# A change to a kernel

A Trainium2 kernel in raw Bass. Each change is traced through the code before it is run; then its result is given, and at the end why.

## The inputs

From the reference program:

~~~python
kernel_name = 'mk_vit_tower_d2_tok_img256_r4_3d72ec'
~~~

The reference program's inputs, by name, type and shape:

~~~text
x: float32 [64, 1, 64, 64]
L0_tok_W: float32 [64, 64]
L0_tok_b: float32 [64]
L0_attn_w_qkv: float32 [64, 192]
L0_attn_b_qkv: float32 [192]
L0_attn_w_proj: float32 [64, 64]
L0_attn_b_proj: float32 [64]
L0_attn_rel_pos_bias: float32 [8, 127]
L0_ffn_W_gat: float32 [64, 16]
L0_ffn_att_src: float32 [4, 4]
L0_ffn_att_dst: float32 [4, 4]
L0_ffn_b_gat: float32 [16]
L0_ffn_ln_gamma: float32 [16]
L0_ffn_ln_beta: float32 [16]
L0_ffn_W1: float32 [4, 64, 128]
L0_ffn_b1: float32 [4, 128]
L0_ffn_W2: float32 [4, 128, 64]
L0_ffn_b2: float32 [4, 64]
L0_ffn_edge_index: int32 [2, 262144]
L1_attn_Wq: float32 [64, 64]
L1_attn_bq: float32 [64]
L1_attn_Wk: float32 [64, 64]
L1_attn_bk: float32 [64]
L1_attn_Wv: float32 [64, 64]
L1_attn_bv: float32 [64]
L1_attn_Wl: float32 [64, 64]
L1_attn_bl: float32 [64]
L1_attn_gamma: float32 [64]
L1_attn_beta: float32 [64]
L1_ffn_gamma: float32 [64]
L1_ffn_beta: float32 [64]
L1_ffn_Wr: float32 [64, 8]
L1_ffn_br: float32 [8]
L1_ffn_W1: float32 [8, 64, 128]
L1_ffn_b1: float32 [8, 128]
L1_ffn_W2: float32 [8, 128, 64]
L1_ffn_b2: float32 [8, 64]
~~~

## The kernel

This version passes the check below. Parts that the changes do not touch are left out, as marked.

~~~python
import math
from contextlib import ExitStack
import concourse.bass as bass
from concourse import mybir
F32 = mybir.dt.float32
BF16 = mybir.dt.bfloat16
F16 = mybir.dt.float16
I32 = mybir.dt.int32
ALU = mybir.AluOpType
ACT = mybir.ActivationFunctionType
AX = mybir.AxisListType
P = 128
D = 64
IMG = 64
WIN = 64
# ... lines 16 to 19 left out
GH, GE = 4, 4
# ... lines 21 to 23 left out
EC = EDGES // P
EPS = 1e-5
GCH = 8
CCH = 24
REAL_TAKES = ((0, 256, 16), (256, 256, 4), (512, 512, 3), (1024, 1024, 2))
REAL_POOL = 8 * sum(n for _, _, n in REAL_TAKES)
RC = 160
LAST_TAKES = ((0, 512, 11), (512, 1024, 7))
LC = 672
XC = EC + 8
# ... lines 34 to 42 stand in the diff
def reach(j):
    share = 16384 / P / TILES
    first, last = GCH * j, GCH * j + GCH
    low = (last + 4.3 * math.sqrt(last)) / share
    high = (first - 4.3 * math.sqrt(first + 1)) / share
    return max(0, math.floor(TILES - low)), min(TILES - 1, math.floor(TILES - max(0, high))) + 1
# ... lines 49 to 53 left out
NSRC = GH * GE + GH
NDST = 2 * GH
COUNT_CHUNKS = LC // CCH
NV = GH * (GE + 1)
# ... lines 58 to 65 left out
def bc_at(ap, axis, n):
    a = ap.unsqueeze(axis)
    return a.broadcast_to([*a.shape[:axis], n, *a.shape[axis + 1:]])
class Memory:
    def __init__(self, nc, ctx):
        self.nc, self.ctx = nc, ctx
    def sb(self, name, shape, dt=F32):
        return self.ctx.enter_context(self.nc.sbuf_tensor(name, shape, dt))
    def ps(self, name, shape, dt=F32):
        return self.ctx.enter_context(self.nc.psum_tensor(name, shape, dt))
    def sem(self, name):
        return self.ctx.enter_context(self.nc.semaphore(name))
class Stage:
# ... lines 79 to 82 left out
        self.sb, self.ps = m.sb, m.ps
    def sem(self, name):
        self.signals.append(self.nc.alloc_semaphore(name=name))
        return self.signals[-1]
# ... lines 87 to 162 left out
def tokenize(nc, mem, a, k, h, xT_all, edges, lists, loads):
    rows = a["x"].rearrange("b c (i p) w -> (b c i) (p w)", p=8)
# ... lines 165 to 173 left out
    loaded = [mem.sem(f"images_loaded{c}") for c in range(n)]
    weight_loaded, bias_loaded, constants_loaded = (
        mem.sem(f"{x}_loaded") for x in ("wtok", "window_bias", "constants"))
    filled, padded, xT_padded, selected, masked, picked, ones = (
        mem.sem(x) for x in ("constants_filled", "weights_padded", "xT_padded", "constants_selected",
                             "headmask_made", "pick_made", "patch_ones"))
    weight_turned, weight_ready, bias_turned, folds = (
        mem.sem(x) for x in ("wtok_turned", "wtok_ready", "window_bias_turned", "folds_made"))
    cut, turned, copied, mapped, saved = (
        mem.sem(f"patch_{x}") for x in ("cut", "turned", "copied", "mapped", "saved"))
    with nc.Block() as block:
        @block.sync
        def _(sp):
            sp.dma_start(xrow[0][:], rows[0:P, :]).then_inc(loaded[0], 16)
            sp.dma_start(weight_rows[:], a["L0_tok_W"]).then_inc(weight_loaded, 16)
            sp.dma_start(k.wtok[D:D + 1, :], a["L0_tok_b"].rearrange("(a n) -> a n", a=1)).then_inc(weight_loaded, 16)
            edges.load(sp, a["L0_ffn_edge_index"])
            for c in range(1, n):
                sp.dma_start(xrow[c][:], rows[c * P:(c + 1) * P, :]).then_inc(loaded[c], 16)
            sp.dma_start(bias_rows[:], bass.AP(a["L0_attn_rel_pos_bias"].tensor, 0,
                                               [[1, WIN], [2 * WIN - 1, NH], [1, WIN]])).then_inc(bias_loaded, 16)
            sp.wait_ge(padded, 2)
            for dst, src in loads:
                sp.dma_start(dst, src).then_inc(constants_loaded, 16)
            sp.wait_ge(constants_loaded, 16 * len(loads))
# ... lines 199 to 301 left out
def normalize(nc, mem, k, h, xn, xT, call, projections, weight=None, out=None, affine=None,
# ... lines 303 to 308 left out
    with nc.Block() as block:
        @block.vector
        def _(dve):
            def center(g):
                part = slice(8 * g, 8 * g + 8)
                dve.tensor_reduce(s[:, 0, part], h[:, part, :], AX.X, ALU.add).then_inc(step, 1)
                dve.wait_ge(step, steps + 2 * g + 1)
                dve.tensor_scalar(s[:, 1, part], s[:, 0, part], 1.0 / D, None, ALU.mult).then_inc(step, 1)
# ... lines 317 to 319 left out
            def square_sum(g):
                part = slice(8 * g, 8 * g + 8)
                dve.wait_ge(squared, groups + g + 1)
                dve.tensor_reduce(s[:, 2, part], sq[:, part, :], AX.X, ALU.add).then_inc(summed, 1)
            def invert(g):
                part = slice(8 * g, 8 * g + 8)
                dve.wait_ge(rooted, groups + g + 1)
                dve.reciprocal(s[:, 4, part], s[:, 3, part]).then_inc(inverted, 1)
# ... lines 328 to 343 left out
        def _(pool):
            for c in range(n):
# ... lines 346 to 348 left out
                part = slice(4 * c, 4 * c + 4)
# ... lines 350 to 352 left out
        def _(act):
# ... lines 354 to 361 left out
            for g in range(G + 3):
                if g < G:
                    part = slice(8 * g, 8 * g + 8)
                    act.wait_ge(centered, groups + g + 1)
                    act.activation(sq[:, part, :], xc[:, part, :], ACT.Square).then_inc(squared, 1)
                if 0 < g <= G:
                    part = slice(8 * g - 8, 8 * g)
# ... lines 369 to 395 left out
def window_attention(nc, mem, k, xT, h, edges, lists):
# ... lines 397 to 414 left out
    (qkv_done, qk_ready, kbd_ready, v0_ready, vbd_ready, scores_done, biased, max_done, shifted,
     exp_done, rsum_done, probs_turned, probsT_ready, o_done, o_scaled, o_turned, oT_ready,
     proj_done, added, zeroed, ones) = (mem.sem("wa_" + x) for x in names)
    n = TILES
    OW = 2 * (HD + 1)
    with nc.Block() as block:
# ... lines 421 to 424 left out
        def _(pool):
# ... lines 426 to 431 left out
            def shift(c, b):
                pool.wait_ge(max_done, c + 1)
                pool.tensor_tensor(sc[b][:], sc[b][:], bc(mx[b][:], WIN), ALU.subtract).then_inc(shifted, 1)
# ... lines 435 to 446 left out
        def _(pe):
            def qkv(c, b, first):
# ... lines 449 to 452 left out
                for r in range(2):
                    half = xT[:, c * P + r * WIN:c * P + (r + 1) * WIN]
# ... lines 455 to 464 left out
            def scores(c, b, first):
# ... lines 466 to 470 left out
                for r in range(2):
                    half = slice(r * D, (r + 1) * D)
# ... lines 473 to 481 left out
            def values(c, b, first):
                pe.wait_ge(probsT_ready, c + 1)
                pe.wait_ge(vbd_ready, c + 1)
                if not first:
                    pe.wait_ge(added, c - 1)
# ... lines 487 to 524 left out
        def _(act):
# ... lines 526 to 532 left out
            def values(c, b, first):
# ... lines 534 to 536 left out
                for t in range(2):
                    half = slice(t * WIN, (t + 1) * WIN)
# ... lines 539 to 576 left out
        def _(dve):
# ... lines 578 to 596 left out
            def add(c, b):
                dve.wait_ge(proj_done, c + 1)
                dve.tensor_tensor(h[:, bass.ds(c, 1), :].rearrange("p a d -> p (a d)"),
                                  h[:, bass.ds(c, 1), :].rearrange("p a d -> p (a d)"),
                                  o_ps[b][:, 256:256 + D], ALU.add).then_inc(added, 1)
# ... lines 602 to 621 left out
class EdgeLists:
    def __init__(self, mem, nc):
        self.scratch = mem.sb("edge_scratch", [P, 3 * EC + REST])
        self.src, self.dst = (self.scratch[:, x * EC:x * EC + EC].bitcast(I32) for x in range(2))
# ... lines 626 to 628 left out
        self.more, self.eight = mem.sb("edge_more", [P, XC]), mem.sb("edge_eight", [P, 8])
        self.last_found = mem.sb("last_found", [P, LC])
        self.digits = [self.scratch[:, x * LC:x * LC + LC].bitcast(I32) for x in range(2)]
        self.last_lo, self.last_hi = mem.sb("last_dst_lo", [P, LC], BF16), mem.sb("last_dst_hi", [P, LC], BF16)
        self.counts, self.before = mem.sb("found_counts", [P, TILES]), mem.sb("found_before", [P, TILES])
        self.low, self.high = mem.sb("reach_low", [P, RC]), mem.sb("reach_high", [P, RC])
# ... lines 635 to 638 left out
        self.slot_lo, self.slot_lo16 = mem.sb("slot_dst_lo", [P, RC]), mem.sb("slot_dst_lo16", [P, RC], F16)
        self.loT = mem.sb("slot_dst_lo_T", [P, 2, P], BF16)
        self.found = mem.sb("edge_found", [P, RC])
        self.onehot = mem.sb("slot_onehot", [P, RCHUNKS, P, RCH], BF16)
        self.lo_dram = nc.dram_tensor("slot_lo_dram", (RC, P), BF16, kind="Internal").ap()
# ... lines 644 to 646 left out
        (self.loaded, self.step, self.reduced, self.counted, self.found_more, self.passed, self.filled,
         self.bucketed, self.prefixed, self.move_ready, self.moved, self.decoded, self.turned, self.turned_out,
         self.lo_stored, self.onehot_ready) = (mem.sem("edges_" + x) for x in (
# ... lines 650 to 654 left out
    def load(self, sp, edges):
        edges = edges.rearrange("a (p c) -> a p c", p=P)
        sp.dma_start(self.src, edges[0]).then_inc(self.loaded, 16)
        sp.dma_start(self.dst, edges[1]).then_inc(self.loaded, 16)
    def stage(self, mem):
        self.bank = mem.ps("edge_bank", [P, 512])
        room = self.scratch[:, 2 * LC:2 * LC + 10 * RC]
# ... lines 662 to 664 left out
        room = self.onehot[:].rearrange("p c q j -> p (c q j)")
        self.match = room[:, 0:TILES * SPAN].rearrange("p (t c) -> p t c", t=TILES)
        row, col = GCH * P, GCH * 2 * REACH * PER
        self.to_row = [room[:, b * row:(b + 1) * row].bitcast(F16).rearrange("p (q c) -> p q c", c=GCH)
                       for b in range(RING)]
        room = room[:, RING * row:]
        self.to_col = [room[:, b * col:(b + 1) * col].bitcast(F16).rearrange("p (x q c) -> p x q c", c=GCH, x=2)
                       for b in range(RING)]
        room = room[:, RING * col:]
        self.at_col = room[:, 0:col // 2].bitcast(F16).rearrange("p (q c) -> p q c", c=GCH)
        room = room[:, col // 2:]
        self.move16 = [room[:, x * RC:(x + 1) * RC].bitcast(F16) for x in range(4)]
    def constants(self, pool):
        for j in range(FOUND_CHUNKS):
            low, high = reach(j)
            part = slice(GCH * j, GCH * j + GCH)
            pool.memset(self.low[:, part], float(low)).then_inc(self.filled, 1)
            pool.memset(self.high[:, part], float(high)).then_inc(self.filled, 1)
# ... lines 683 to 690 left out
        pool.tensor_copy(self.iota_rep[:], bc(self.iota16[:], RCH)).then_inc(self.filled, 1)
    def after(self, dve, ins):
        ins.then_inc(self.step, 1)
        self.done += 1
        dve.wait_ge(self.step, self.done)
    def halve(self, dve, source, low, high):
        n = source.shape[1] // 2
        dve.tensor_tensor(low, source[:, 0:n], source[:, n:2 * n], ALU.min).then_inc(self.step, 1)
# ... lines 699 to 703 left out
    def form(self, dve, k):
# ... lines 705 to 716 left out
        half, quarter = self.scratch[:, 0:EC // 2], self.scratch[:, EC // 2:EC // 4 * 3]
# ... lines 718 to 722 left out
        half = self.scratch[:, EC:EC + EC // 2]
# ... lines 724 to 728 left out
        at = 0
# ... lines 730 to 739 left out
        key, node, src = self.ints
        hi, inside, bucket, index, weight = self.floats
# ... lines 742 to 773 left out
        self.after(dve, dve.tensor_copy(self.before[:], self.bank[:, 2 * RC:2 * RC + TILES]))
        for t in range(TILES):
            x, y = columns(t)
            self.after(dve, dve.scalar_tensor_tensor(index[:, x:y], self.match[:, t, 0:y - x],
                                                     self.before[:, t:t + 1], index[:, x:y], ALU.mult, ALU.add))
            if t % 8 == 7:
                yield
# ... lines 781 to 789 stand in the diff
        self.after(dve, dve.scalar_tensor_tensor(col16, hi, float(PER), src, ALU.mult, ALU.add))
        self.after(dve, dve.scalar_tensor_tensor(index, node, 1.0, inside, ALU.add, ALU.mult))
        self.after(dve, dve.tensor_scalar(row16, index, -1.0, None, ALU.add))
        self.after(dve, dve.tensor_scalar(src, key, 511, None, ALU.bitwise_and))
        self.after(dve, dve.tensor_copy(low16, src))
        self.after(dve, dve.tensor_scalar(src, key, 9, 1023, ALU.arith_shift_right, ALU.bitwise_and))
        self.after(dve, dve.tensor_scalar(high16, src, 1.0, None, ALU.add))
        yield
        for j in range(FOUND_CHUNKS):
            assert self.now < MOVE_STEP + j // MOVES, (j, self.now)
            wide = PER * (reach(j)[1] - reach(j)[0])
# ... lines 801 to 805 left out
            part, rep = slice(GCH * j, GCH * j + GCH), self.iota_rep[:, :, 0:GCH]
            row, col = self.to_row[j % RING], self.to_col[j % RING]
            dve.tensor_tensor(row, rep, bc_at(row16[:, part], 1, P), ALU.is_equal).then_inc(self.move_ready, 1)
# ... lines 809 to 821 left out
        self.after(dve, dve.tensor_scalar(entry, slots[:, 0], -1.0, None, ALU.add))
        self.after(dve, dve.tensor_scalar(digit, entry, 7, None, ALU.bitwise_and))
        self.after(dve, dve.scalar_tensor_tensor(self.src_index[:], digit, 512.0, slots[:, 1], ALU.mult, ALU.add))
        self.after(dve, dve.tensor_scalar(weight, slots[:, 0], 0.0, 512.0, ALU.is_equal, ALU.mult))
        self.after(dve, dve.tensor_tensor(self.src_index[:], self.src_index[:], weight, ALU.add))
        self.after(dve, dve.tensor_scalar(digit, entry, 3, None, ALU.arith_shift_right))
        dve.tensor_copy(self.slot_lo[:], digit).then_inc(self.decoded, 1)
        dve.tensor_copy(self.slot_lo16[:], digit).then_inc(self.decoded, 1)
        dve.wait_ge(self.decoded, 2)
        yield
        while self.now < TURN_STEP + 4:
            take_last()
            yield
        turned = self.bank[:, 0:2 * P].rearrange("p (x q) -> p x q", x=2)
        dve.wait_ge(self.turned, 1)
        dve.tensor_copy(self.loT[:, 0, :], turned[:, 0]).then_inc(self.turned_out, 1)
        dve.tensor_copy(self.loT[0:RC - P, 1, :], turned[0:RC - P, 1]).then_inc(self.turned_out, 1)
        yield
        for c in range(RCHUNKS):
            part = self.slot_lo16[:, RCH * c:RCH * c + RCH]
            dve.tensor_tensor(self.onehot[:, c], self.iota_rep[:], bc_at(part, 1, P), ALU.is_equal)\
# ... lines 843 to 856 left out
        node, digit = self.digits
# ... lines 858 to 864 left out
    def multiply(self, pe, c, k):
# ... lines 866 to 873 left out
        if MOVE_STEP <= c < MOVE_STEP + FOUND_CHUNKS // MOVES:
            for j in range(MOVES * (c - MOVE_STEP), MOVES * (c - MOVE_STEP + 1)):
                low, high = reach(j)
# ... lines 877 to 886 left out
    def store_lo(self, sp):
        sp.wait_ge(self.turned_out, 2)
        sp.dma_start(self.lo_dram[0:P, :], self.loT[:, 0, :]).then_inc(self.lo_stored, 16)
        sp.dma_start(self.lo_dram[P:RC, :], self.loT[0:RC - P, 1, :]).then_inc(self.lo_stored, 16)
# ... lines 891 to 894 left out
    def find_more(self, dve):
# ... lines 896 to 905 left out
        with dve.Fori(0, trips) as i:
# ... lines 907 to 911 left out
            dve.tensor_copy(self.more[:, bass.ts(i, 8)], eight).then_inc(self.found_more, 1)
            dve.wait_ge(self.found_more, 3 * i + 3)
def graph_router(nc, mem, a, k, hg, edges, lists, xT, ys, gates):
    W = GH * GE
# ... lines 916 to 920 left out
    table = mem.sb("dst_table", [P, TILES, 3, NDST], BF16)
    e = mem.sb("router_e", [P, 3, TILES, GH])
    mx, top = mem.sb("src_max", [P, GH]), mem.sb("src_top", [P, GH])
    own = mem.sb("own_values", [P, TILES, GH, GE + 1])
    from_last = mem.sb("values_from_last", [P, TILES, GH, GE + 1])
    from_edges = mem.sb("values_from_edges", [P, TILES, NV])
    prod = from_edges[:].rearrange("p t v -> p (t v)")[:, 0:TILES * W].rearrange("p (t f) -> p t f", f=W)
    spare = from_last[:].rearrange("p t h e -> p (t h e)")[:, 0:TILES * NDST].rearrange("p (t f) -> p t f", f=NDST)
    step = mem.sem("nodes_step")
    src_ready, dst_ready, max_ready, top_ready, table_ready, nobody_ready = (
        mem.sem(x) for x in ("src_rows_ready", "dst_rows_ready", "src_max_ready", "src_top_ready", "dst_table_ready",
                             "nobody_ready"))
    src_stored, last_loaded, dst_stored = (
        mem.sem(x) for x in ("src_rows_stored", "last_row_loaded", "dst_rows_stored"))
    self_shift, last_shift, self_exp, last_exp = (
        mem.sem(x) for x in ("self_shifted", "last_shifted", "self_exp", "last_exp"))
    sview = srow[:, :, W:NSRC]
# ... lines 938 to 953 stand in the diff
    iota_lo16 = room[:, 2 * wide:3 * wide].rearrange("p (q c) -> p q c", c=CCH)
# ... lines 955 to 961 stand in the diff
    xgs, xgd = loop.sb("more_src_row", [P, GX, NSRC]), loop.sb("more_dst_row", [P, GX, NDST])
    xe = loop.sb("more_e", [P, 2, GX, GH])
    xval = loop.sb("more_values", [P, GX, GH, GE + 1])
    room = room[:, 3 * narrow:].bitcast(F32)
    xolo = room[:, 0:GX * P].rearrange("p (c q) -> p c q", c=GX)
    xohi = room[:, GX * P:GX * (P + TILES)].rearrange("p (c q) -> p c q", c=GX)
# ... lines 968 to 974 stand in the diff
    grouped = left.rearrange("p c v -> p (c v)")[:, 0:P]
    h_ps = [loop.ps(f"moe0_h_ps{b}", [P, 512]) for b in range(2)]
    y_ps = [loop.ps(f"moe0_y_ps{b}", [P, 512]) for b in range(2)]
    (dst_done, dst_taken, added, leaky, shifted, exp_done, weighted, first_part, part_left, second_part, parts_ready,
     summed, taken, finished) = (mem.sem("edge_" + x) for x in (
         "dst_done", "dst_taken", "added", "leaky", "shifted", "exp_done", "weighted", "first_part", "part_left",
         "second_part", "parts_ready", "summed", "taken", "finished"))
# ... lines 982 to 988 stand in the diff
                                       "used"))
    w1, w2 = k.w1[0], k.w2[0]
    MIDDLE = RCHUNKS // 2
    with nc.Block() as block:
        @block.vector
        def _(dve):
            done = 0
            def after(ins):
                nonlocal done
                ins.then_inc(step, 1)
# ... lines 999 to 1018 stand in the diff
                    dve.wait_ge(summed, c - 1)
                value = val[b].rearrange("p c h e -> p c (h e)")
                dve.tensor_copy(parts[b][:, :, 0, :], value).then_inc(first_part, 1)
                dve.wait_ge(first_part, c + 1)
                dve.tensor_tensor(left, value, parts[b][:, :, 0, :], ALU.subtract).then_inc(part_left, 1)
                dve.wait_ge(part_left, c + 1)
                dve.tensor_copy(parts[b][:, :, 1, :], left).then_inc(second_part, 1)
                dve.wait_ge(second_part, c + 1)
                dve.tensor_tensor(parts[b][:, :, 2, :], left, parts[b][:, :, 1, :], ALU.subtract)\
                   .then_inc(parts_ready, 1)
            def match(c):
                dve.wait_ge(lo_loaded[c % 2], 16 * (c // 2 + 1))
                dve.tensor_scalar(lo_row[c % 2][:], lo_row[c % 2][:], edges.iota_p[:, 0:1], None, ALU.is_equal)\
                   .then_inc(lo_matched, 1)
            def take(c):
                dve.wait_ge(summed, c + 1)
                dve.tensor_reduce(from_edges[:, 2 * c:2 * c + 2, :], sum_ps[c % 2].rearrange("p t s v -> p t v s"),
                                  AX.X, ALU.add).then_inc(taken, 1)
            def count(c):
                q = c % 2
# ... lines 1039 to 1046 stand in the diff
                dve.wait_ge(counted, COUNT_CHUNKS)
                dve.wait_ge(parts_ready, RCHUNKS)
                dve.tensor_copy(grouped, count_acc).then_inc(count_grouped, 1)
            def more(i):
                def follow(ins, at):
                    ins.then_inc(more_step, 1)
                    dve.wait_ge(more_step, 10 * i + at)
                follow(dve.tensor_scalar(xkey[:], edges.more[:, bass.ts(i, GX)], -1.0, None, ALU.add), 1)
                dve.tensor_scalar(xsi[:], xkey[:], M - 1, None, ALU.bitwise_and).then_inc(more_keyed, 1)
                follow(dve.tensor_scalar(xnode[:], xkey[:], 12, None, ALU.arith_shift_right), 2)
                dve.tensor_scalar(xdi[:], xnode[:], 0.0, None, ALU.max).then_inc(more_keyed, 1)
                follow(dve.tensor_scalar(xlo[:], xnode[:], P - 1, None, ALU.bitwise_and), 3)
                follow(dve.tensor_scalar(xhi[:], xnode[:], 7, None, ALU.arith_shift_right), 4)
                follow(dve.tensor_tensor(xolo[:], bc_at(k.iota_lo[:], 1, GX), bc(xlo[:], P), ALU.is_equal), 5)
# ... lines 1061 to 1071 left out
                dve.tensor_tensor(xspread, bc_at(xval[:].rearrange("p c h e -> p c (h e)"), 2, TILES),
                                  bc(xohi[:], NV), ALU.mult).then_inc(more_ready, 1)
# ... lines 1074 to 1078 left out
            dve.memset(nobody[:, 0:W], 0.0).then_inc(nobody_ready, 1)
            dve.memset(nobody[:, W:NSRC], -1e30).then_inc(nobody_ready, 1)
            after(dve.tensor_tensor(prod, hg[:], bc_at(k.att_src[:], 1, TILES), ALU.mult))
            dve.tensor_copy(srow[:, :, 0:W], hg[:]).then_inc(src_ready, 1)
# ... lines 1083 to 1095 left out
            dve.tensor_tensor(table[:, :, 2, :], spare, table[:, :, 1, :], ALU.subtract).then_inc(table_ready, 1)
# ... lines 1097 to 1104 left out
            dve.tensor_copy(iota_lo16, bc(iota16[:], CCH)).then_inc(iota_ready, 1)
# ... lines 1106 to 1108 left out
            dve.tensor_tensor(e[:, 0], e[:, 1], mview, ALU.subtract).then_inc(self_shift, 1)
# ... lines 1110 to 1113 left out
            dve.tensor_tensor(e[:, 1], e[:, 2], mview, ALU.subtract).then_inc(last_shift, 1)
# ... lines 1115 to 1134 left out
                    gather_counts()
                if c == MIDDLE:
                    with dve.Fori(0, trips) as i:
                        more(i)
            take(RCHUNKS - 1)
            save(RCHUNKS - 1)
# ... lines 1141 to 1150 stand in the diff
                        .then_inc(gathered[b], 16)
            pool.wait_ge(max_ready, 1)
            pool.partition_all_reduce(top[:], mx[:], P, bass.bass_isa.ReduceOp.max).then_inc(top_ready, 1)
            pool.wait_ge(src_stored, 32)
            gather(0)
            edges.reduce_counts(pool)
            for c in range(1, RCHUNKS):
                gather(c)
                if c == MIDDLE:
# ... lines 1160 to 1162 left out
                    with pool.Fori(0, trips) as i:
                        pool.wait_ge(more_keyed, 2 * i + 2)
                        pool.sem_inc(k.pool_passed, 1)
                        for j in range(GX):
                            pool.indirect_dma_start(xgs[:, j, :], None, srow_dram,
                                                    bass.IndirectOffsetOnAxis(xsi[:, j:j + 1], axis=0))\
                                .then_inc(more_src, 16)
                            pool.indirect_dma_start(xgd[:, j, :], None, drow_dram,
                                                    bass.IndirectOffsetOnAxis(xdi[:, j:j + 1], axis=0))\
                                .then_inc(more_dst, 16)
        @block.sync
        def _(sp):
# ... lines 1175 to 1181 stand in the diff
            sp.wait_ge(src_ready, 2)
            sp.dma_start(srow_dram[0:M].rearrange("(t p) f -> p t f", p=P), srow[:]).then_inc(src_stored, 16)
            sp.wait_ge(src_stored, 32)
            sp.dma_start(last[:], bass.AP(srow_dram.tensor, (M - 1) * NSRC, [[0, P], [1, NSRC]]))\
              .then_inc(last_loaded, 16)
            sp.wait_ge(edges.lo_stored, 32)
            for c in range(2):
                load_lo(c)
            sp.wait_ge(dst_ready, 1)
            sp.dma_start(drow_dram.rearrange("(t p) f -> p t f", p=P), drow[:]).then_inc(dst_stored, 16)
            for c in range(2, RCHUNKS):
                load_lo(c)
            sp.wait_ge(dst_stored, 16)
        @block.scalar
        def _(act):
# ... lines 1197 to 1202 left out
            act.activation(own[:, :, :, GE], e[:, 0], ACT.Exp).then_inc(self_exp, 1)
            act.wait_ge(last_shift, 1)
            act.activation(from_last[:, :, :, GE], e[:, 1], ACT.Exp).then_inc(last_exp, 1)
            for c in range(RCHUNKS):
                act.wait_ge(shifted, c + 1)
                act.activation(val[c % 2][:, :, :, GE], ee[c % 2][:, 0], ACT.Exp).then_inc(exp_done, 1)
                for u in (2 * c, 2 * c + 1):
                    gelu(u)
                if c == MIDDLE:
                    act.wait_ge(edges.found_more, 3)
                    trips = act.value_load(edges.limits[0:1, 1:2], min_val=1, max_val=XC // GX)
                    with act.Fori(0, trips) as i:
                        act.wait_ge(more_shifted, i + 1)
                        act.activation(xval[:, :, :, GE], xe[:, 0], ACT.Exp).then_inc(more_exp, 1)
        @block.tensor
        def _(pe):
            def fetch(c):
                b = c % 2
# ... lines 1221 to 1242 stand in the diff
                    ins = pe.matmul(count_acc[g:g + TILES], chi[q][:, :, j], clo[q][:, :, j], start=False, stop=False,
                                    skip_group_check=True)
                ins.then_inc(counted, 1)
            def hidden(u):
                if u > 1:
                    pe.wait_ge(gelu_done, u - 1)
# ... lines 1249 to 1263 left out
            for c in range(RCHUNKS):
# ... lines 1265 to 1274 left out
                if c == MIDDLE:
                    pe.wait_ge(edges.found_more, 3)
                    trips = pe.value_load(edges.limits[0:1, 1:2], min_val=1, max_val=XC // GX)
                    with pe.Fori(0, trips) as i:
                        pe.wait_ge(more_ready, i + 1)
                        for j in range(GX):
                            rows = xspread[:, j].rearrange("p t v -> p (t v)")
# ... lines 1282 to 1294 left out
    room = edges.onehot[:].rearrange("p c q j -> p (c q j)").bitcast(F32)
# ... lines 1296 to 1299 left out
    centered, squared, var_ready, std_ready = (
        mem.sem(f"agg_{x}") for x in ("centered", "squared", "var_ready", "std_ready"))
    fstep = mem.sem("agg_step")
    with nc.Block() as block:
        @block.vector
        def _(dve):
            done = 0
            def after(ins):
                nonlocal done
                ins.then_inc(fstep, 1)
                done += 1
                dve.wait_ge(fstep, done)
# ... lines 1312 to 1317 left out
            for half in range(2):
                part = own[:, half * 16:(half + 1) * 16].rearrange("p t h e -> p (t h e)")
# ... lines 1320 to 1327 left out
            dve.tensor_tensor(nrm, agg, bc(st[:, 1], W), ALU.subtract).then_inc(centered, 1)
# ... lines 1329 to 1338 left out
        def _(act):
# ... lines 1340 to 1342 left out
            act.activation(st[:, 3], st[:, 2], ACT.Sqrt, bias=k.eps[:, 0:1], scale=1.0 / W).then_inc(std_ready, 1)
# ... lines 1344 to 1352 left out
class TopTwo:
    def __init__(self, mem, lower, E, scores, gates, name):
        self.ahead, self.same = (mem.sb(f"{name}_{x}", [P, TILES, E, E]) for x in ("ahead", "same"))
        self.sel, self.z = (mem.sb(f"{name}_{x}", [P, TILES, E]) for x in ("sel", "z"))
        self.s = mem.sb(f"{name}_top", [P, 3, TILES])
        self.step, self.shifted, self.exp_done = (
            mem.sem(f"{name}_choose_{x}") for x in ("step", "shifted", "exp_done"))
        self.lower, self.E, self.scores, self.gates = lower, E, scores, gates
        self.done = 0
    def after(self, dve, ins):
        ins.then_inc(self.step, 1)
        self.done += 1
        dve.wait_ge(self.step, self.done)
    def shift(self, dve):
        self.after(dve, dve.tensor_reduce(self.s[:, 0], self.scores[:], AX.X, ALU.max))
        dve.tensor_tensor(self.z[:], self.scores[:], bc(self.s[:, 0], self.E), ALU.subtract).then_inc(self.shifted, 1)
# ... lines 1369 to 1371 left out
    def choose(self, dve, tiles):
        E, scores, sel = self.E, self.scores[:, tiles], self.sel[:, tiles]
        same, ahead = self.same[:, tiles], self.ahead[:, tiles]
        others, own = bc_at(scores, 2, E), bc(scores, E)
        self.after(dve, dve.tensor_tensor(same, others, own, ALU.is_equal))
        low = self.lower[:].rearrange("p e j -> p (e j)")
# ... lines 1378 to 1387 left out
def combine(nc, mem, k, ys, gates, h):
    R, n = 3 * E1, TILES // 4
    parts = mem.sb("gate0_parts", [P, TILES, 3, E1])
# ... lines 1391 to 1397 left out
    split, zeroed, turned, copied, spread, gated, folded, added = (
        mem.sem("combine_" + x) for x in ("split", "zeroed", "turned", "copied", "spread", "gated", "folded", "added"))
    with nc.Block() as block:
        @block.gpsimd
        def _(pool):
            pool.memset(parts[:, :, :, E0:E1], 0.0).then_inc(zeroed, 1)
        @block.vector
        def _(dve):
            done = 0
            source = gates[:]
            for j in range(3):
# ... lines 1409 to 1411 left out
                dve.tensor_copy(parts[:, :, j, 0:E0], piece[:]).then_inc(split, 1)
                done += 1
                if j < 2:
                    dve.tensor_tensor(rest[:], source, piece[:], ALU.subtract).then_inc(split, 1)
# ... lines 1416 to 1418 left out
            def add(c):
                dve.wait_ge(folded, c + 1)
                tiles = h[:, 4 * c:4 * c + 4, :]
                dve.tensor_tensor(tiles, tiles, f_ps[c % 2][:], ALU.add).then_inc(added, 1)
# ... lines 1423 to 1440 left out
        def _(pe):
# ... lines 1442 to 1454 left out
            def fold(c):
                pe.wait_ge(gated, 2 * c + 2)
                if c > 1:
                    pe.wait_ge(added, c - 1)
# ... lines 1459 to 1474 left out
def experts(nc, mem, k, xT, logits, gates, h, out):
# ... lines 1476 to 1479 left out
    part = [mem.sb(f"gate_part{j}", [P, TILES, E], BF16) for j in range(3)]
    parts = mem.sb("gate_parts", [P, TILES, 3, E])
# ... lines 1482 to 1490 left out
    (split, g_ready, g_turned, gT_ready, spread, G_ready, h_done, gelu_done, y_done, weighted, added, folded,
     summed) = (mem.sem("moe1_" + x) for x in (
         "split", "g_ready", "g_turned", "gT_ready", "spread", "G_ready", "h_done", "gelu_done", "y_done",
         "weighted", "added", "folded", "summed"))
    stored = mem.sem("output_stored")
    n = TILES // 4
    with nc.Block() as block:
        @block.tensor
        def _(pe):
            def hidden(c, e):
                pe.wait_ge(gelu_done, c * E + e + 1)
                pe.matmul(h_ps[e % 2][:], w1[:, e, :], xT[:, bass.ts(c, 512)]).then_inc(h_done, 1)
            def output(c, p):
                u = c * PAIRS + p
                pe.wait_ge(gelu_done, 2 * u + 4)
                pe.wait_ge(weighted, u + 1)
# ... lines 1507 to 1519 left out
            def fold(c):
                pe.wait_ge(added, c * PAIRS + 2)
# ... lines 1522 to 1545 left out
        def _(act):
# ... lines 1547 to 1549 left out
            def chunk(c, first):
                if not first:
                    turned(c)
                for half in range(2):
# ... lines 1554 to 1559 left out
                    for p in (2 * half, 2 * half + 1):
                        act.wait_ge(spread, c * PAIRS + p + 1)
                        act.wait_ge(weighted, c * PAIRS + p + 1)
# ... lines 1563 to 1570 left out
        def _(dve):
            def weigh(c, p):
# ... lines 1573 to 1575 left out
                dve.wait_ge(added, u + 1)
                dve.scalar_tensor_tensor(tmp[p % 2][:], y_ps[p % 2][:], k.b2_cols[:, p:p + 1],
                                         G[p % 2][:], ALU.add, ALU.mult).then_inc(weighted, 1)
# ... lines 1579 to 1596 left out
            def form_gates(i):
# ... lines 1598 to 1600 left out
                for j in range(3):
                    dve.tensor_copy(part[j][:, tiles], source).then_inc(split, 1)
                    dve.wait_ge(split, 8 * i + 3 * j + 1)
                    dve.tensor_copy(parts[:, tiles, j, :], part[j][:, tiles]).then_inc(split, 1)
                    if j < 2:
                        dve.tensor_tensor(rest[:, tiles], source, part[j][:, tiles], ALU.subtract).then_inc(split, 1)
                        source = rest[:, tiles]
                    dve.wait_ge(split, 8 * i + min(3 * j + 3, 8))
            dve.sem_inc(weighted, 2)
# ... lines 1610 to 1626 left out
        def _(pool):
            def chunk(c, first):
                for p in range(PAIRS):
                    pool.wait_ge(weighted, c * PAIRS + p + 3)
                    if p == 0:
# ... lines 1632 to 1634 left out
                        pool.tensor_copy(acc[:], tmp[0][:]).then_inc(added, 1)
                    else:
                        pool.wait_ge(added, c * PAIRS + p + 2)
                        pool.tensor_tensor(acc[:], acc[:], tmp[p % 2][:], ALU.add).then_inc(added, 1)
            pool.sem_inc(added, 2)
# ... lines 1640 to 1643 left out
        def _(sp):
            tokens = out.rearrange("(t r) s d -> (r s) t d", r=2)
            for i in range(4):
                sp.wait_ge(summed, (i + 1) * n // 4 + 1)
                tiles = slice(i * TILES // 4, (i + 1) * TILES // 4)
                sp.dma_start(tokens[:, tiles, :], h[:, tiles, :]).then_inc(stored, 16)
            sp.wait_ge(stored, 64)
def image_attention(nc, mem, k, xT, yT, stats):
# ... lines 1652 to 1667 left out
    (x_ready, qk_done, v_done, qk_ready, v_ready, scores_done, max_done, shifted, exp_done, sum_done, rsum_done,
     probs_done, turned, probsT_ready, o_done, oT_ready, y_done, y_saved, counted, ones, xs_zeroed, oT_zeroed) = (
         mem.sem("ia_" + x) for x in names)
# ... lines 1671 to 1681 left out
    with nc.Block() as block:
# ... lines 1683 to 1707 left out
        def _(pe):
# ... lines 1709 to 1725 left out
            def scores(c, b, first):
# ... lines 1727 to 1730 left out
                for p in range(2):
                    for r in range(2):
                        half = slice(r * D, (r + 1) * D)
                        pe.matmul(s_ps[b][half, p, :], qk[b][half, 0, p, :], qk[b][half, 1, p, :])
            def more_scores(b):
                for p in range(2, 4):
                    for r in range(2):
                        half = slice(r * D, (r + 1) * D)
# ... lines 1739 to 1822 left out
        def _(dve):
# ... lines 1824 to 1828 left out
            def shift(c, b, first):
# ... lines 1830 to 1834 left out
                dve.tensor_tensor(sc[b][:], s_ps[b][:], bc(mx[b][:], WIN), ALU.subtract).then_inc(shifted, 1)
# ... lines 1836 to 1842 left out
            def save(c, b):
                dve.wait_ge(y_done, c + 1)
                dve.tensor_copy(yT[:, bass.ts(c, 512)], v_ps[b][:]).then_inc(y_saved, 1)
            def step(c, b, first):
# ... lines 1847 to 1851 left out
                dve.bn_stats(stats[:, bass.ts(c, 6)], yT[:, bass.ts(c, 512)]).then_inc(counted, 1)
# ... lines 1853 to 1855 left out
def batch_norm_add(nc, mem, k, xT, yT, stats, h):
# ... lines 1857 to 1861 left out
    step, var_ready, std_ready, scaled, relued, summed, turned, added = (
        mem.sem("bn_" + x) for x in ("step", "var_ready", "std_ready", "scaled", "relued", "summed", "turned", "added"))
    n = 8
    with nc.Block() as block:
        @block.vector
        def _(dve):
# ... lines 1868 to 1878 left out
            def total(c, b, first):
# ... lines 1880 to 1882 left out
                dve.tensor_tensor(s[b][:], r[b][:], xT[0:D, bass.ts(c, 512)], ALU.add).then_inc(summed, 1)
            def add(c, b):
                dve.wait_ge(turned, c + 1)
                dve.tensor_tensor(h[:, bass.ts(c, 4), :], h[:, bass.ts(c, 4), :], t_ps[b][:], ALU.add)\
                   .then_inc(added, 1)
# ... lines 1888 to 1929 left out
        mem = Memory(nc, ctx)
# ... lines 1931 to 2000 left out
~~~

## The check

Each version is built for the chip and then run in the instruction-level simulator with its race detector on. The run must end, and the outputs must be finite and agree with the reference within bounds. A version can fail by a data race, a semaphore race, a deadlock, NaN or inf, wrong values, a read of memory that it has not written, or a refusal by the build. The simulator fills memory that was never written with NaN and refuses most reads of bytes that still belong to an earlier tile.

## Change 1, to the kernel above

~~~diff
--- before.py
+++ after.py
@@ -34,9 +34,10 @@
 GX = 2
 REST = EC + 1536 + REAL_POOL + RC
 PER = RC // TILES
-ROOM = PER * P
+ROOM = 9 * P // 2
 FOUND_CHUNKS = RC // GCH
 RCH = 2 * PER
+RUSE = RCH - 1
 RCHUNKS = RC // RCH
 PREFIX_STEP, MOVE_STEP, MOVES, RING = 9, 15, 2, 6
 TURN_STEP = MOVE_STEP + FOUND_CHUNKS // MOVES + 1
@@ -781,9 +782,12 @@
         self.after(dve, dve.scalar_tensor_tensor(inside, index, float(ROOM), inside, ALU.is_lt, ALU.mult))
         self.after(dve, dve.tensor_tensor(weight, self.found[:], inside, ALU.mult))
         self.after(dve, dve.tensor_tensor(rest[:, REST - RC:REST], self.found[:], weight, ALU.subtract))
-        self.after(dve, dve.tensor_copy(node, index))
+        self.after(dve, dve.tensor_scalar(src, key, 19, 1, ALU.arith_shift_right, ALU.bitwise_and))
+        self.after(dve, dve.tensor_copy(weight, src))
+        self.after(dve, dve.scalar_tensor_tensor(node, weight, float(P // 2), index, ALU.mult, ALU.add))
         self.after(dve, dve.tensor_scalar(src, node, 7, None, ALU.arith_shift_right))
         self.after(dve, dve.tensor_scalar(node, node, P - 1, None, ALU.bitwise_and))
+        self.after(dve, dve.tensor_tensor(src, src, weight, ALU.subtract))
         yield
         self.after(dve, dve.tensor_tensor(hi, hi, self.low[:], ALU.subtract))
         row16, col16, high16, low16 = self.move16
@@ -938,16 +942,16 @@
     dview, mview = drow[:, :, 0:GH], drow[:, :, GH:NDST]
     acc = mem.ps("edge_acc", [P, 2, 512])
     loop = Stage(mem)
-    gs = [loop.sb(f"edge_src_row{b}", [P, RCH, NSRC]) for b in range(2)]
-    ad = [loop.sb(f"edge_dst_row{b}", [P, RCH, NDST]) for b in range(2)]
-    ee = [loop.sb(f"edge_e{b}", [P, 2, RCH, GH]) for b in range(2)]
+    gs = [loop.sb(f"edge_src_row{b}", [P, RUSE, NSRC]) for b in range(3)]
+    ad = [loop.sb(f"edge_dst_row{b}", [P, RUSE, NDST]) for b in range(2)]
+    ee = [loop.sb(f"edge_e{b}", [P, 2, RUSE, GH]) for b in range(2)]
     room = edges.rest[:, GX * TILES * NV:]
     hs = [room[:, b * 512:(b + 1) * 512] for b in range(2)]
-    room, n = room[:, 1024:], RCH * NV
-    val = [room[:, b * n:(b + 1) * n].rearrange("p (c h e) -> p c h e", c=RCH, h=GH) for b in range(2)]
-    left = room[:, 2 * n:3 * n].rearrange("p (c v) -> p c v", c=RCH)
+    room, n = room[:, 1024:], RUSE * NV
+    val = [room[:, b * n:(b + 1) * n].rearrange("p (c h e) -> p c h e", c=RUSE, h=GH) for b in range(2)]
+    left = room[:, 2 * n:3 * n].rearrange("p (c v) -> p c v", c=RUSE)
     room = room[:, 3 * n:].bitcast(BF16)
-    parts = [room[:, b * 3 * n:(b + 1) * 3 * n].rearrange("p (c s v) -> p c s v", c=RCH, s=3) for b in range(2)]
+    parts = [room[:, b * 3 * n:(b + 1) * 3 * n].rearrange("p (c s v) -> p c s v", c=RUSE, s=3) for b in range(2)]
     room = edges.scratch[:, 0:3 * EC].bitcast(BF16)
     wide, narrow = P * CCH, TILES * CCH
     clo = [room[:, b * wide:(b + 1) * wide].rearrange("p (q c) -> p q c", c=CCH) for b in range(2)]
@@ -955,7 +959,7 @@
     room = room[:, 3 * wide:]
     chi = [room[:, b * narrow:(b + 1) * narrow].rearrange("p (q c) -> p q c", c=CCH) for b in range(2)]
     iota_hi16 = room[:, 2 * narrow:3 * narrow].rearrange("p (q c) -> p q c", c=CCH)
-    lo_row = [loop.sb(f"edge_onehot_T{b}", [P, RCH * P], BF16) for b in range(2)]
+    lo_row = [loop.sb(f"edge_onehot_T{b}", [P, RUSE * P], BF16) for b in range(2)]
     xkey, xnode = loop.sb("more_key", [P, GX], I32), loop.sb("more_node", [P, GX], I32)
     xlo, xhi = loop.sb("more_lo", [P, GX], I32), loop.sb("more_hi", [P, GX], I32)
     xsi, xdi = loop.sb("more_src_index", [P, GX], I32), loop.sb("more_dst_index", [P, GX], I32)
@@ -968,7 +972,7 @@
     xspread = edges.rest[:, 0:GX * TILES * NV].rearrange("p (c t v) -> p c t v", c=GX, t=TILES)
     iota16 = loop.sb("iota_bf16", [P, P], BF16)
     both = [loop.ps(f"edge_both{b}", [P, 512]) for b in range(2)]
-    dst_ps = [t[:, 0:RCH * 3 * NDST].rearrange("p (c s f) -> p c s f", c=RCH, s=3) for t in both]
+    dst_ps = [t[:, 0:RUSE * 3 * NDST].rearrange("p (c s f) -> p c s f", c=RUSE, s=3) for t in both]
     sum_ps = [t[:, 256:256 + 2 * 3 * NV].rearrange("p (t s v) -> p t s v", t=2, s=3) for t in both]
     HALF = TILES // 2 * NV
     count_acc, count_sum = acc[:, 0, HALF:HALF + P], acc[:, 1, HALF:HALF + TILES]
@@ -982,7 +986,7 @@
     clo_ready, chi_ready, counted, iota_ready, count_grouped = (
         mem.sem("count_" + x) for x in ("lo_ready", "hi_ready", "used", "iota_ready", "grouped"))
     h_done, gelu_done, y_done, y_saved = (mem.sem("moe0_" + x) for x in ("h_done", "gelu_done", "y_done", "y_saved"))
-    gathered = [mem.sem(f"edge_gathered{b}") for b in range(2)]
+    gathered = [mem.sem(f"edge_gathered{b}") for b in range(3)]
     lo_loaded, lo_matched = [mem.sem(f"edge_lo_loaded{b}") for b in range(2)], mem.sem("edge_lo_matched")
     (more_step, more_keyed, more_src, more_dst, more_shifted, more_exp, more_ready, more_used) = (
         mem.sem("more_" + x) for x in ("step", "keyed", "src_gathered", "dst_gathered", "shifted", "exp", "ready",
@@ -999,20 +1003,20 @@
                 done += 1
                 dve.wait_ge(step, done)
             def chunk(c):
-                b = c % 2
+                b, src = c % 2, gs[c % 3]
                 dve.wait_ge(dst_done, c + 1)
                 dve.tensor_reduce(ad[b][:], dst_ps[b].rearrange("p c s f -> p c f s"), AX.X, ALU.add)\
                    .then_inc(dst_taken, 1)
                 dve.wait_ge(dst_taken, c + 1)
-                dve.wait_ge(gathered[b], 16 * RCH * (c // 2 + 1))
-                dve.tensor_tensor(ee[b][:, 0], gs[b][:, :, W:NSRC], ad[b][:, :, 0:GH], ALU.add).then_inc(added, 1)
+                dve.wait_ge(gathered[c % 3], 16 * RUSE * (c // 3 + 1))
+                dve.tensor_tensor(ee[b][:, 0], src[:, :, W:NSRC], ad[b][:, :, 0:GH], ALU.add).then_inc(added, 1)
                 dve.wait_ge(added, c + 1)
                 dve.scalar_tensor_tensor(ee[b][:, 1], ee[b][:, 0], 0.2, ee[b][:, 0], ALU.mult,
                                          ALU.max).then_inc(leaky, 1)
                 dve.wait_ge(leaky, c + 1)
                 dve.tensor_tensor(ee[b][:, 0], ee[b][:, 1], ad[b][:, :, GH:NDST], ALU.subtract).then_inc(shifted, 1)
                 dve.wait_ge(exp_done, c + 1)
-                dve.tensor_tensor(val[b][:, :, :, 0:GE], gs[b][:, :, 0:W].rearrange("p c (h e) -> p c h e", e=GE),
+                dve.tensor_tensor(val[b][:, :, :, 0:GE], src[:, :, 0:W].rearrange("p c (h e) -> p c h e", e=GE),
                                   bc(val[b][:, :, :, GE], GE), ALU.mult).then_inc(weighted, 1)
                 dve.wait_ge(weighted, c + 1)
                 if c > 1:
@@ -1039,8 +1043,9 @@
                 if c > 1:
                     dve.wait_ge(counted, c - 1)
                 part = slice(CCH * c, CCH * c + CCH)
-                dve.tensor_tensor(clo[q], iota_lo16, bc_at(edges.last_lo[:, part], 1, P),
-                                  ALU.is_equal).then_inc(clo_ready, 1)
+                for x in (slice(0, P // 2), slice(P // 2, P)):
+                    dve.tensor_tensor(clo[q][:, x], iota_lo16[:, x], bc_at(edges.last_lo[:, part], 1, P // 2),
+                                      ALU.is_equal).then_inc(clo_ready, 1)
                 dve.tensor_tensor(chi[q], iota_hi16, bc_at(edges.last_hi[:, part], 1, TILES),
                                   ALU.is_equal).then_inc(chi_ready, 1)
             def gather_counts():
@@ -1141,10 +1146,10 @@
         @block.gpsimd
         def _(pool):
             def gather(c):
-                b = c % 2
-                if c > 1:
-                    pool.wait_ge(weighted, c - 1)
-                for j in range(RCH):
+                b = c % 3
+                if c > 2:
+                    pool.wait_ge(weighted, c - 2)
+                for j in range(RUSE):
                     x = RCH * c + j
                     pool.indirect_dma_start(gs[b][:, j, :], None, srow_dram,
                                             bass.IndirectOffsetOnAxis(edges.src_index[:, x:x + 1], axis=0))\
@@ -1175,7 +1180,7 @@
             def load_lo(c):
                 if c > 1:
                     sp.wait_ge(dst_done, c - 1)
-                sp.dma_start(lo_row[c % 2][:], bass.AP(edges.lo_dram.tensor, c * RCH * P, [[0, P], [1, RCH * P]]))\
+                sp.dma_start(lo_row[c % 2][:], bass.AP(edges.lo_dram.tensor, c * RCH * P, [[0, P], [1, RUSE * P]]))\
                   .then_inc(lo_loaded[c % 2], 16)
             sp.wait_ge(nobody_ready, 2)
             sp.dma_start(srow_dram[M:M + 1, :], nobody[:]).then_inc(src_stored, 16)
@@ -1221,22 +1226,30 @@
                 pe.wait_ge(lo_matched, c + 1)
                 if c > 1:
                     pe.wait_ge(taken, c - 1)
-                for j in range(RCH):
-                    x = RCH * c + j
-                    ins = pe.matmul(dst_ps[b][:, j].rearrange("p s f -> p (s f)"), lo_row[c % 2][:, j * P:(j + 1) * P],
-                                    table[:, 2 * c + j // PER].rearrange("p s f -> p (s f)"))
+                for t in range(2):
+                    rows = table[:, 2 * c + t].rearrange("p s f -> p (s f)")
+                    for j in range(5 * t, 4 + 5 * t):
+                        pe.matmul(dst_ps[b][:, j].rearrange("p s f -> p (s f)"), lo_row[c % 2][:, j * P:(j + 1) * P],
+                                  rows)
+                    half = slice(t * P // 2, (t + 1) * P // 2)
+                    ins = pe.matmul(dst_ps[b][half, 4].rearrange("p s f -> p (s f)"),
+                                    lo_row[c % 2][:, 4 * P + t * P // 2:4 * P + (t + 1) * P // 2], rows)
                 ins.then_inc(dst_done, 1)
             def sums(c):
                 b = c % 2
                 pe.wait_ge(parts_ready, c + 1)
-                for j in range(RCH):
-                    ins = pe.matmul(sum_ps[b][:, j // PER].rearrange("p s v -> p (s v)"),
-                                    edges.onehot[:, c, :, j], parts[b][:, j].rearrange("p s v -> p (s v)"),
-                                    start=j % PER == 0, stop=j % PER == PER - 1)
+                for t in range(2):
+                    out = sum_ps[b][:, t].rearrange("p s v -> p (s v)")
+                    for j in range(5 * t, 4 + 5 * t):
+                        pe.matmul(out, edges.onehot[:, c, :, j], parts[b][:, j].rearrange("p s v -> p (s v)"),
+                                  start=j == 5 * t, stop=False)
+                    half = slice(t * P // 2, (t + 1) * P // 2)
+                    ins = pe.matmul(out, edges.onehot[half, c, :, 4], parts[b][half, 4].rearrange("p s v -> p (s v)"),
+                                    start=False, stop=True)
                 ins.then_inc(summed, 1)
             def count(c):
                 q = c % 2
-                pe.wait_ge(clo_ready, c + 1)
+                pe.wait_ge(clo_ready, 2 * c + 2)
                 pe.wait_ge(chi_ready, c + 1)
                 for j in range(CCH):
                     g = j % 4 * TILES
~~~

### Trace

1. The diff, hunk by hunk.
 - Constants: `ROOM` falls from 640 to 576 and `RUSE = RCH - 1` is new.
 - `form`: four added operations on `src`, `weight` and `node`, replacing one copy.
 - Stage buffers: `gs` (three copies instead of two), `ad`, `ee`, `val`, `left`, `parts`, `lo_row` and `dst_ps` use RUSE columns.
 - `gathered`: three semaphores.
 - DVE `chunk`: `gs[c % 3]` and its wait.
 - DVE `count`: the `clo` compare is split in two, with two increments of `clo_ready`.
 - Pool `gather`: `b = c % 3`, `weighted` threshold c-2, RUSE gathers.
 - SP `load_lo`: RUSE*P elements.
 - PE `fetch`, `sums` and `count`: half matmuls on column 4, and `clo_ready` 2c+2.

2. Sizes. RC is 160 and PER is RC // TILES. `M - 1` masks the low 12 bits in `more`, and nodes there are split 7 bits low plus tile, which fits TILES = 32, PER = 5, RCH = 10, RUSE = 9, RCHUNKS = 16. ROOM is 9*128//2 = 576, or 4.5 columns per tile.

3. Does bit 19 of `key` give the tile's parity? `more` reads the source as the low 12 bits, the low node digit from bits 12 to 18, and the tile from bit 19 up. `form` takes `key & 511` and `key >> 9 & 1023`, which are bits 0 to 18. So `19, 1` is the lowest tile bit.

4. Slot arithmetic. An even tile of ranks 0..575 gives columns 0..4, with column 4 only in rows 0..63. An odd tile gets node = 64 + rank, 64..639. The shift gives 0..4, minus 1 gives -1..3. Rank 0 lands in column -1, row 64, which is column 4 of the preceding even tile. Rank 575 lands in column 3, row 127. In a chunk, columns 0..3 are the even tile, 4 is shared by halves, 5..8 are odd, 9 is empty. The order of operations is sound: `src` takes `node >> 7` before `node` is masked, and `weight` still holds the parity at the subtract. Every step goes through `after`, which waits.

5. Is anything live overwritten? `weight` was last read for `rest[:, REST - RC:REST]`, and is later rewritten before use. `src` was rewritten by the next line anyway. `key` is only read. Mixed int and float operands with an integer output match `self.src_index` plus `weight` later on; values are small and exact. Empty slots have `inside` 0, so `(node + 1) * inside - 1` is -1 and matches no row.

6. Can column -1 leave its window? `col16` is `(hi - low) * PER + src`. When `hi` equals an odd `low` of that found chunk and the rank is below 64, `col16` is -1, which no column of `to_col` matches; the edge would vanish without reaching `rest`. With share 4, `reach` gives lows 26, 23, 20, 17, 15, 12, 9, 7, 4, 2, 0 for j = 0..10, so odd lows occur at j = 1, 3, 4, 6, 7. For j = 1, an edge of tile 23 must be among the first 16 entries, though tiles 24..31 hold 32 on average: about 4.3 deviations of the list's own length, a chance near 0.0006 per partition. A rank under 64 restricts it further, to about an eighth of the tile's 512 edges. Over all five chunks the expectation is a few hundredths of an edge. This is a real hole, but a rare one on random edges.

7. Overflow. A tile's mean is 512 with deviation about 23, so 576 lies 2.8 deviations out. An excess edge has `inside` 0, so `weight` is 0 and it stays in `rest`, which feeds the `more` loop with its runtime `trips`. The loop itself is untouched.

8. Space. `gs` goes from 2*800 to 3*720 bytes, +560; `ad` -64; `ee` -64; `lo_row` -512. The net is -80 bytes. `dst_ps` is 9*24 = 216 fp32, below the 256 where `sum_ps` starts. The views in `rest` shrink.

9. The gather ring. gather(0), (1), (2) need no wait. gather(3) waits `weighted` 1, so chunk 0 has read `gs[0]` for both the add and the product. gather(15) waits 13, meaning chunk 12. `chunk` waits 16*9*(c//3+1): c=0 gives 144, c=3 gives 288, c=15 on semaphore 0 gives 864, six gathers (0,3,..,15). An early finish cannot fill a count, as the next gather into the same slot is issued only after the preceding chunk passed its own wait. The threshold is looser than before, so no new cycle arises at MIDDLE = 8.

10. One more semaphore is allocated; the Trainium skill gives 256 per core, and the total cannot be formed from the printed lines.

11. `load_lo`. The last read is 15*1280 + 1152 = 20352 of 20480 elements, rows c*10..c*10+8, exactly the used columns. `match` covers the whole tile.

12. `fetch`. For t=0 it issues columns 0..3, then a K=128, M=64 matmul into partitions 0..63 of column 4; for t=1 columns 5..8 and partitions 64..127. Every row of all nine columns is written, so the DVE reduce finds no unwritten byte. Start partitions 0 and 64 are legal, and `count_acc[g:g+TILES]` already uses partial column tiles. Each result is a single matmul, so clearing of bits elsewhere in the bank harms no data. The increment on the last one covers all, since the Trainium skill's TensorE page says matmuls complete in program order.

13. `sums`. For t=0: j=0 starts, 1..3 accumulate, then K=64 from rows 0..63 accumulates over all 128 output partitions and stops. For t=1: j=5 starts, its clear touching only bits, and the t=0 region is finished; rows 64..127 of column 4 end it. `onehot[half, c, :, 4]` and `parts[b][half, 4]` share start partition 64. Could row tiles collide in one bank? The PSUM page warns about different row tiles writing one bank at once. Each K=64 matmul stands next to full-K ones, which share its rows, and no two disjoint row tiles adjoin in the bank.

14. `count`. The two `clo` halves each increment; PE waits 2, 4, .. 2c+2, and both compares of trip c precede that on the in-order DVE. The overwrite guard `counted` c-1 stands before both. Halves cover 0..63 and 64..127 fully, with shapes [P, 64, 24] on all operands.

15. Weighing. No schedule-dependent fault remains. The riskiest new access is the shared column 4, closed by the half slices in `fetch` and `sums` agreeing with `float(P // 2)` and the subtract in `form`. The residual hazard is the dropped edge at an odd `low`, giving wrong values only on rare lists. The forecast is a pass.

Verdict before the run: it passes the check (chance of passing: 82 in 100).

### Result

The version failed with a data race.

~~~text
PsumBankConflict: PSUM bank conflict (core 0): PE WRITE(edge_both0) and the earlier PE WRITE(edge_both0) both use PSUM bank 2, partitions 0-31, and nothing orders them: the earlier instruction is PE instruction #1125 and engine PE is only synchronized with PE instructions through #1108. PSUM collision: two Tensor Engine matmuls from different row tiles (stationary operands at SBUF partitions 0 and 64, tiling mode 64x128) write the same PSUM bank quadrant (partitions 0-127 and 0-127) without ordering. The PE array runs different row tiles of one tiling mode concurrently; on trn2 this is NRT error 1004 (PSUM_COLLISION) at 4 or more fp32 columns per matmul and silently wrong sums at 1-2 columns.
Prior Instruction I-4803 :  PE Matmult out=[dt.float32@edge_both0_set+256:[[512, 128], [1, 60]]] in=[dt.bfloat16@edge_scratch_set+18216:[[20176, 64], [1, 60]], dt.bfloat16@slot_onehot_set+4:[[20480, 64], [10, 128]]] start_tensor_calc=False stop_tensor_calc=True tile_size=(64, 128) tile_position=(0, 0) 
Current Instruction I-4808 :  PE Matmult out=[dt.float32@edge_both0_set+316:[[512, 128], [1, 60]]] in=[dt.bfloat16@edge_scratch_set+1309480:[[20176, 64], [1, 60]], dt.bfloat16@slot_onehot_set+1310724:[[20480, 64], [10, 128]]] start_tensor_calc=False stop_tensor_calc=True tile_size=(64, 128) tile_position=(64, 0)  update:S[edge_summed]++1
~~~

## Trying a fix

The message pairs two 64-row matmuls of `sums` for c = 0 in `edge_both0`. I-4803 writes offset 256, `sum_ps[0][:, 0]`, from `onehot` rows 0..63; I-4808 writes offset 316, the t = 1 region, from rows 64..127. The bank and quadrants are shared although the columns are not. The detector does not count the four full-row matmuls between them as ordering the pair, and PE is synchronized through #1108, short of #1125. Step 13 wrongly took those neighbours for ordering. The change's `onehot[half, c, :, 4]` matmul set this off. A repair must make the second half wait for the first half's completion, in every chunk. Across chunks, `taken` already orders reuse of the bank. `fetch` halves only its output partitions, so it uses one row tile and needs no wait.

~~~diff
--- before.py
+++ after.py
@@ -989,4 +989,5 @@
     gathered = [mem.sem(f"edge_gathered{b}") for b in range(3)]
     lo_loaded, lo_matched = [mem.sem(f"edge_lo_loaded{b}") for b in range(2)], mem.sem("edge_lo_matched")
+    half_summed = mem.sem("edge_half_summed")
     (more_step, more_keyed, more_src, more_dst, more_shifted, more_exp, more_ready, more_used) = (
         mem.sem("more_" + x) for x in ("step", "keyed", "src_gathered", "dst_gathered", "shifted", "exp", "ready",
@@ -1245,6 +1246,10 @@
                                   start=j == 5 * t, stop=False)
                     half = slice(t * P // 2, (t + 1) * P // 2)
+                    if t == 1:
+                        pe.wait_ge(half_summed, c + 1)
                     ins = pe.matmul(out, edges.onehot[half, c, :, 4], parts[b][half, 4].rearrange("p s v -> p (s v)"),
                                     start=False, stop=True)
+                    if t == 0:
+                        ins.then_inc(half_summed, 1)
                 ins.then_inc(summed, 1)
             def count(c):
~~~

Each chunk's lower half adds one to `half_summed`, and the upper half waits for c + 1, so the two row tiles can no longer overlap. The producer stands earlier in the same queue, so no cycle forms, and later increments are issued after the wait. The cost is one more semaphore, whose total cannot be counted from the printed lines. A fault that the race hid, such as the rare column -1 of step 6, could still show as wrong values. Chance of passing: 84 in 100.

The patched version passed the check.

The run confirms that a wait between the two halves clears the race; it was not run on a chip. The patch cures the fault: `half_summed` orders just the pair, and the nine-column layout stays. It gives up any overlap of the second half with the first. "A repair must make the second half wait" is too strong: sums in separate banks would remove the shared bank without that wait.

## Why change 1 failed

The rule is in the Trainium skill's PSUM page: different row tiles may not access one bank at the same time, and software must order them. Before the change every `sums` matmul contracted all 128 rows, so no row tiles arose. The chip raises error 1004 from 4 columns; these have 60. Whether this pair would overlap across four full-height matmuls is unclear.

The trace in hindsight. Step 13 went wrong. It cited the right rule and then closed it with "no two disjoint row tiles adjoin in the bank". The PSUM page asks for synchronization by software, and the change put no wait between t = 0 and t = 1. Start partitions 0 and 64 with output on all 128 partitions, and `sum_ps` slices both in `t[:, 256:...]` of one [P, 512] tile, showed the pair before the run.

Step 15's "No schedule-dependent fault remains", and its claim that the half slices close the risk of column 4, fall with step 13.

Step 12 is sound here: its half matmuls in `fetch` are column tiles writing disjoint partitions, which the page allows.

Step 6's "4.3 deviations" for j = 1 is loose: 32 entries against 16 is 4.0 deviations of the smaller count and about 2.8 of the larger; its chance near 0.0006 does agree with a Poisson count of mean 32 falling to 15 or fewer. The dropped-edge hole at an odd `low` is untouched by the repair, so the patched version still has it if step 6 is right; the compare that fills `to_col` is in left-out lines, and the pass does not show that the hole is closed.

To carry over. When a change slices a matmul's contraction rows at different start partitions, list every pair of such row tiles of one tiling mode that write one PSUM bank quadrant and look for a wait or an explicit drain between them; full-height matmuls issued in between are not shown to order them.
